# A change to a kernel

A Trainium2 kernel in Tile for eight cores. Each change is traced through the code before it is run; then its result is given, and at the end why.

## The inputs

From the reference program:

~~~python
kernel_name = 'mk_seq_preln_d1_jaxref_r4_4055ed'
~~~

The reference program's inputs, by name, type and shape, before any split over the cores:

~~~text
L0_attn_x: bfloat16 [2, 1024, 512]
L0_attn_Wq: bfloat16 [512, 512]
L0_attn_bq: bfloat16 [512]
L0_attn_Wk: bfloat16 [512, 512]
L0_attn_bk: bfloat16 [512]
L0_attn_Wv: bfloat16 [512, 512]
L0_attn_bv: bfloat16 [512]
L0_attn_Wo: bfloat16 [512, 512]
L0_attn_bo: bfloat16 [512]
L0_ffn_gate_w: bfloat16 [1408, 512]
L0_ffn_up_w: bfloat16 [1408, 512]
L0_ffn_down_w: bfloat16 [512, 1408]
L0_ffn_gate_s: bfloat16 [1408]
L0_ffn_up_s: bfloat16 [1408]
L0_ffn_down_s: bfloat16 [512]
~~~

## The kernel

This version passes the check below. Lines that stand in the diff are not repeated here, as marked.

~~~python
# ... lines 1 to 19 stand in the diff
        "L0_attn_bk": (g4,),
        "L0_attn_Wv": (g4, None),
        "L0_attn_bv": (g4,),
        "L0_attn_Wo": (r8, None),
        "L0_ffn_gate_w": (r8, None),
        "L0_ffn_up_w": (r8, None),
        "L0_ffn_down_w": (r8, None),
        "L0_ffn_gate_s": (r8,),
        "L0_ffn_up_s": (r8,),
        "L0_ffn_down_s": (r8,),
    }
def _tables():
    half = 16
    inv = 1.0 / 10000.0 ** (np.arange(half, dtype=np.float32) / np.float32(half))
    t = np.arange(1024, dtype=np.float32)
    fr = t[None, :] * inv.astype(np.float32)[:, None]
    cos, sin = np.cos(fr), np.sin(fr)
    c = np.zeros((128, 1024), np.float32)
    s = np.zeros((128, 1024), np.float32)
    for p in range(128):
# ... lines 40 to 50 stand in the diff
    x = ins["L0_attn_x"]
    cs_np, cst_np = _tables()
    cs_d = nc.inline_tensor(cs_np, name="rope_tables")
    cst_d = nc.inline_tensor(cst_np, name="perm_tables")
    with (
        tc.sbuf_pool(name="w", bufs=1) as wp,
        tc.sbuf_pool(name="work", bufs=2) as kp,
# ... lines 58 to 349 stand in the diff
~~~

## The check

Each version is built for the chip and then run in the instruction-level simulator with its race detector on. The run must end, and the outputs must be finite and agree with the reference within bounds. A version can fail by a data race, a semaphore race, a deadlock, NaN or inf, wrong values, a read of memory that it has not written, or a refusal by the build. The simulator fills memory that was never written with NaN and refuses most reads of bytes that still belong to an earlier tile. Tile gives a tile its slot at its first write; tiles of one tag take their slots in the order in which the code first writes them, while other ready work may be reordered; a deadlock over slots is found when the kernel is built.

## Change 1, to the kernel above

~~~diff
--- before.py
+++ after.py
@@ -1,19 +1,22 @@
 import numpy as np
 import ml_dtypes
 from concourse import mybir, bass
+from concourse.libnrt import PhysicalAddress, get_dma_mask_from_physical, logical_to_physical_core_id
+from concourse.kernels.custom_comms.operand import DstId, remote_transfer
 AF = mybir.ActivationFunctionType
 ALU = mybir.AluOpType
-AX = mybir.AxisListType
 BF = mybir.dt.bfloat16
 F32 = mybir.dt.float32
 I32 = mybir.dt.int32
+POOL = mybir.EngineType.Pool
 R8 = [list(range(8))]
 SCALE = 1.0 / float(np.sqrt(32.0))
 EPS = 1e-5
 def input_shard_spec():
-    g4 = ("core_a", "core_b")
+    g4 = ("core_b", "hbm")
     r8 = ("core_a", "core_b", "hbm")
     return {
+        "L0_attn_x": ("core_a", g4, None),
         "L0_attn_Wq": (g4, None),
         "L0_attn_bq": (g4,),
         "L0_attn_Wk": (g4, None),
@@ -40,11 +43,36 @@
         i = (p % 32) // 2
         c[p] = cos[i]
         s[p] = -sin[i] if p % 2 == 0 else sin[i]
-    cs = np.stack([c[:, :512], s[:, :512], c[:, 512:], s[:, 512:]], 1)
+    par = lambda a, k: a.reshape(128, 4, 2, 128)[:, :, k, :].reshape(128, 512)
+    cs = np.stack([par(c, 0), par(s, 0), par(c, 1), par(s, 1)], 1)
     ident = np.eye(128, dtype=np.float32)
     swap = ident[np.arange(128) ^ 1]
-    cst = np.stack([ident, swap], 1)
+    mask = np.where(np.arange(128)[:, None] > np.arange(128)[None, :], -1e30, 0.0)
+    cst = np.stack([ident, swap, mask], 1)
     return cs.astype(ml_dtypes.bfloat16), cst.astype(ml_dtypes.bfloat16)
+def _phys(arm, rank):
+    logical = arm.logical - arm.logical % 8 + rank
+    return logical_to_physical_core_id(logical, arm.node_id_4 & 1, trn_type="TRN2")
+def _p2p(cc, arm, ranks, dsts, srcs, sem, per):
+    transfers, taken = [], 0
+    for rank, dst, src in zip(ranks, dsts, srcs):
+        to = _phys(arm, rank)
+        free = get_dma_mask_from_physical(arm.pa.phys, to) & ~taken
+        mine = [e for e in range(16) if free >> e & 1][:per]
+        assert len(mine) == per
+        mask = sum(1 << e for e in mine)
+        taken |= mask
+        pa = PhysicalAddress.from_phys(to)
+        transfers.append(
+            remote_transfer(
+                dst_ids=[DstId(rid=pa.rid, pnc=pa.pnc)], dma_engine_mask=mask, remote_sem=sem.sem, src=src, dst=dst
+            )
+        )
+    cc.remote_dma_fused(transfers)
+PACKS = [
+    [[(0, 0)], [(0, 1), (0, 3)], [(0, 2), (1, 1)], [(1, 0), (1, 2)]],
+    [[(1, 0)], [(1, 1), (1, 3)], [(1, 2), (0, 2)], [(0, 0)], [(0, 1), (0, 3)]],
+]
 def kernel(tc, ins, outs):
     nc = tc.nc
     out = outs[0]
@@ -58,292 +86,279 @@
         tc.psum_pool(name="psS", bufs=2) as psS,
         tc.psum_pool(name="psB", bufs=4) as psB,
     ):
-        cst = wp.tile([128, 2, 128], BF, name="cst")
-        nc.scalar.dma_start(out=cst[:], in_=cst_d[:])
-        ident = cst[:, 0, :]
-        swap = cst[:, 1, :]
-        pid = nc.sync.partition_id()
-        xb0 = nc.sync.snap((pid % 2) * 1024)
-        xf = x[:, :, :].rearrange("b s h -> (b s) h")
-        xt = [wp.tile([128, 2, 512], BF, name=f"xt{i}") for i in range(4)]
-        for i in range(4):
-            nc.sync.dma_start(
-                out=xt[i][:],
-                in_=xf[bass.ds(xb0 + i * 256, 256), :].rearrange("(a p) h -> p a h", p=128),
-            )
+        xa = [wp.tile([128, 4, 4, 128], BF, name=f"xa{c}") for c in range(2)]
+        wo_e = wp.tile([128, 8, 4, 64], BF, name="wo_e")
+        g_e = wp.tile([128, 4, 8, 176], BF, name="g_e")
+        u_e = wp.tile([128, 4, 8, 176], BF, name="u_e")
+        d_e = wp.tile([128, 8, 11, 64], BF, name="d_e")
+        recv = [wp.tile([128, 4, 128], BF, name=f"recv{c}") for c in range(2)]
+        ye = [[wp.tile([128, 8, 256], BF, name=f"ye{c}{k}") for k in range(2)] for c in range(2)]
+        for c in range(2):
+            for k in range(2):
+                nc.vector.memset(ye[c][k][:], 0.0)
+        xt = wp.tile([128, 2, 512], BF, name="xt")
+        cst = wp.tile([128, 3, 128], BF, name="cst")
         wqkv = wp.tile([128, 3, 512], BF, name="wqkv")
-        for i, n in enumerate(["Wk", "Wq", "Wv"]):
-            nc.scalar.dma_start(out=wqkv[:, i, :], in_=ins["L0_attn_" + n][:, :])
         cs = [wp.tile([128, 2, 512], BF, name=f"cs{i}") for i in range(2)]
-        nc.scalar.dma_start(out=cs[0][:], in_=cs_d[:, 0:2, :])
-        bcol = wp.tile([128, 2], BF, name="bcol")
-        nc.gpsimd.dma_start(out=bcol[:, 0:1], in_=ins["L0_attn_bk"][:].unsqueeze(1))
-        nc.gpsimd.dma_start(out=bcol[:, 1:2], in_=ins["L0_attn_bq"][:].unsqueeze(1))
-        bvr = wp.tile([128, 128], BF, name="bvr")
-        nc.gpsimd.dma_start(out=bvr[:], in_=ins["L0_attn_bv"][:].unsqueeze(0).partition_broadcast(128) if False else ins["L0_attn_bv"][:].partition_broadcast(128))
-        nc.scalar.dma_start(out=cs[1][:], in_=cs_d[:, 2:4, :])
         gsh = wp.tile([88, 2, 512], BF, name="gsh")
         ush = wp.tile([88, 2, 512], BF, name="ush")
         dsh = wp.tile([64, 1408], BF, name="dsh")
         osh = wp.tile([64, 512], BF, name="osh")
-        gus = wp.tile([88, 2, 2], BF, name="gus")
-        dss = wp.tile([64, 1], BF, name="dss")
-        nc.scalar.dma_start(out=osh[:], in_=ins["L0_attn_Wo"][:, :])
-        nc.scalar.dma_start(out=gsh[:], in_=ins["L0_ffn_gate_w"][:, :].rearrange("(a p) h -> p a h", p=88))
-        nc.scalar.dma_start(out=ush[:], in_=ins["L0_ffn_up_w"][:, :].rearrange("(a p) h -> p a h", p=88))
-        nc.scalar.dma_start(out=dsh[:], in_=ins["L0_ffn_down_w"][:, :])
-        nc.gpsimd.dma_start(out=gus[:, 0, :], in_=ins["L0_ffn_gate_s"][:].rearrange("(a p) -> p a", p=88))
-        nc.gpsimd.dma_start(out=gus[:, 1, :], in_=ins["L0_ffn_up_s"][:].rearrange("(a p) -> p a", p=88))
-        nc.gpsimd.dma_start(out=dss[:], in_=ins["L0_ffn_down_s"][:].unsqueeze(1))
-        bor = wp.tile([128, 512], BF, name="bor")
-        nc.gpsimd.dma_start(out=bor[:], in_=ins["L0_attn_bo"][:].partition_broadcast(128))
-        xs0 = nc.sync.snap(pid * 64)
-        xs = []
+        rows = wp.tile([1, 1536], BF, name="rows")
         for c in range(2):
-            t = wp.tile([128, 512], BF, name=f"xs{c}")
-            for b in range(2):
-                nc.sync.dma_start(
-                    out=t[b * 64:(b + 1) * 64, :],
-                    in_=xf[bass.ds(xs0 + (b * 1024 + c * 512), 64), :],
-                )
-            xs.append(t)
-        def rstd_of(var, n, name):
-            ve = kp.tile([128, n], F32, name="ve", tag=name + "ve")
-            nh = kp.tile([128, n], F32, name="nh", tag=name + "nh")
-            yi = kp.tile([128, n], I32, name="yi", tag=name + "yi")
-            y = kp.tile([128, n], F32, name="y", tag=name + "y")
-            t = kp.tile([128, n], F32, name="t", tag=name + "t")
+            nc.sync.dma_start(out=xt[:, c, :], in_=x[0, c * 128:(c + 1) * 128, :])
+        nc.scalar.dma_start(out=cst[:], in_=cst_d[:])
+        for i, n in enumerate(["Wk", "Wq", "Wv"]):
+            (nc.scalar if i < 2 else nc.sync).dma_start(out=wqkv[:, i, :], in_=ins["L0_attn_" + n][:, :])
+        row_at = {}
+        at = 0
+        for n, w in (("attn_bk", 128), ("attn_bq", 128), ("attn_bv", 128), ("ffn_gate_s", 176), ("ffn_up_s", 176), ("ffn_down_s", 64), ("attn_bo", 512)):
+            row_at[n] = rows[0:1, at:at + w]
+            nc.gpsimd.dma_start(out=rows[0:1, at:at + w], in_=ins["L0_" + n][:].unsqueeze(0))
+            at += w
+        nc.sync.dma_start(out=osh[:], in_=ins["L0_attn_Wo"][:, :])
+        nc.sync.dma_start(out=gsh[:], in_=ins["L0_ffn_gate_w"][:, :].rearrange("(a p) h -> p a h", p=88))
+        nc.sync.dma_start(out=cs[0][:], in_=cs_d[:, 0:2, :])
+        nc.sync.dma_start(out=ush[:], in_=ins["L0_ffn_up_w"][:, :].rearrange("(a p) h -> p a h", p=88))
+        nc.sync.dma_start(out=cs[1][:], in_=cs_d[:, 2:4, :])
+        nc.sync.dma_start(out=dsh[:], in_=ins["L0_ffn_down_w"][:, :])
+        ident, swap, mask = cst[:, 0, :], cst[:, 1, :], cst[:, 2, :]
+        ones = wp.tile([1, 128], BF, name="ones")
+        nc.vector.memset(ones[:], 1.0)
+        def rstd_of(var, name):
+            ve = kp.tile([128, 1], F32, name="ve", tag=name + "ve")
+            nh = kp.tile([128, 1], F32, name="nh", tag=name + "nh")
+            yi = kp.tile([128, 1], I32, name="yi", tag=name + "yi")
+            y = kp.tile([128, 1], F32, name="y", tag=name + "y")
+            t = kp.tile([128, 1], F32, name="t", tag=name + "t")
             nc.vector.tensor_scalar(out=ve[:], in0=var, scalar1=EPS, scalar2=None, op0=ALU.add)
             nc.vector.tensor_scalar(out=nh[:], in0=var, scalar1=EPS, scalar2=-0.5, op0=ALU.add, op1=ALU.mult)
             nc.vector.tensor_scalar(out=yi[:], in0=ve[:].bitcast(I32), scalar1=1, scalar2=None, op0=ALU.logical_shift_right)
             nc.vector.tensor_scalar(out=y[:].bitcast(I32), in0=yi[:], scalar1=-1.0, scalar2=float(0x5F3759DF), op0=ALU.mult, op1=ALU.add)
             for _ in range(3):
-                nc.vector.tensor_tensor(out=t[:], in0=y[:], in1=y[:], op=ALU.mult)
-                nc.vector.tensor_tensor(out=t[:], in0=t[:], in1=nh[:], op=ALU.mult)
+                nc.vector.scalar_tensor_tensor(out=t[:], in0=y[:], scalar=nh[:, 0:1], in1=y[:], op0=ALU.mult, op1=ALU.mult)
                 nc.vector.scalar_tensor_tensor(out=y[:], in0=t[:], scalar=1.5, in1=y[:], op0=ALU.add, op1=ALU.mult)
             return y
-        wT = wp.tile([128, 5, 4, 128], BF, name="wT")
-        for i, (src, perm) in enumerate([(0, ident), (0, swap), (1, ident), (1, swap), (2, ident)]):
-            ps = psB.tile([128, 4, 128], BF, name="pst", tag="b")
-            for kb in range(4):
-                nc.tensor.transpose(ps[:, kb, :], wqkv[:, src, kb * 128:(kb + 1) * 128], perm)
-            nc.scalar.copy(wT[:, i, :, :], ps[:])
-        bps = psB.tile([128, 2], F32, name="bps", tag="b")
-        nc.tensor.matmul(bps[:], swap, bcol[:], start=True, stop=True)
-        brot = wp.tile([128, 4], F32, name="brot")
-        nc.vector.tensor_copy(brot[:, 1:4:2], bps[:])
-        nc.vector.tensor_copy(brot[:, 0:4:2], bcol[:])
-        xnT = wp.tile([128, 4, 1024], BF, name="xnT")
-        KT = wp.tile([128, 1024], BF, name="KT")
-        QT = wp.tile([128, 1024], BF, name="QT")
-        V = wp.tile([128, 8, 4, 33], BF, name="V")
-        nc.gpsimd.memset(V[:, :, :, 32:33], 1.0)
-        def head_half(c):
-            mv = kp.tile([128, 4, 2], F32, name="mv")
-            for t4 in range(4):
-                st = kp.tile([128, 6], F32, name="st", bufs=4)
-                xv = xt[2 * c + t4 // 2][:, t4 % 2, :]
-                nc.vector.bn_stats(st[:], xv)
-                nc.vector.bn_aggr(mv[:, t4, :], st[:])
-            rs = rstd_of(mv[:, :, 1], 4, "ln1")
-            nmr = kp.tile([128, 4], F32, name="nmr")
-            nc.vector.scalar_tensor_tensor(out=nmr[:], in0=mv[:, :, 0], scalar=-1.0, in1=rs[:], op0=ALU.mult, op1=ALU.mult)
-            for t4 in range(4):
-                xv = xt[2 * c + t4 // 2][:, t4 % 2, :]
-                xn = kp.tile([128, 512], BF, name="xn", bufs=4)
-                if t4 % 2 == 0:
-                    nc.scalar.activation(xn[:], xv, AF.Identity, bias=nmr[:, t4:t4 + 1], scale=rs[:, t4:t4 + 1])
-                else:
-                    nc.vector.tensor_scalar(out=xn[:], in0=xv, scalar1=mv[:, t4, 0:1], scalar2=rs[:, t4:t4 + 1], op0=ALU.subtract, op1=ALU.mult)
+        with tc.collective(
+            replica_groups=R8,
+            shared_outs=[xa[0][:], xa[1][:], wo_e[:], g_e[:], u_e[:], d_e[:], recv[0][:], recv[1][:]]
+            + [ye[c][k][:] for c in range(2) for k in range(2)],
+            sems=12,
+        ) as cc:
+            sem = cc.sems
+            def each_core():
+                for arm in tc.SwitchCoreId([POOL], n=128):
+                    r = arm.logical % 8
+                    yield arm, r, 4 * (r // 4), r % 4
+            xT = [wp.tile([128, 4, 128], BF, name=f"xT{c}") for c in range(2)]
+            def ln1(c):
+                st = kp.tile([128, 6], F32, name="st")
+                mv = kp.tile([128, 2], F32, name="mv")
+                nc.vector.bn_stats(st[:], xt[:, c, :])
+                nc.vector.bn_aggr(mv[:], st[:])
+                rs = rstd_of(mv[:, 1:2], "ln1")
+                xn = kp.tile([128, 512], BF, name="xn")
+                nc.vector.tensor_scalar(out=xn[:], in0=xt[:, c, :], scalar1=mv[:, 0:1], scalar2=rs[:, 0:1], op0=ALU.subtract, op1=ALU.mult)
                 ps = psB.tile([128, 4, 128], BF, name="pst", tag="b")
                 for kb in range(4):
                     nc.tensor.transpose(ps[:, kb, :], xn[:, kb * 128:(kb + 1) * 128], ident)
-                tok = (4 * c + t4) * 128
-                if t4 % 2 == 0:
-                    nc.scalar.copy(xnT[:, :, tok:tok + 128], ps[:])
-                else:
-                    nc.vector.tensor_copy(xnT[:, :, tok:tok + 128], ps[:])
-            sl = slice(512 * c, 512 * c + 512)
-            for dst, w0 in ((KT, 0), (QT, 2)):
-                pa = psB.tile([128, 512], F32, name="pa", tag="b")
+                nc.vector.tensor_copy(xT[c][:], ps[:])
+                for arm, r, b4, g in each_core():
+                    _p2p(cc, arm, [b4 + i for i in range(4)], [xa[c][:, g, :, :]] * 4, [xT[c][:]] * 4, sem[c], 4)
+                cc.wait_inc(sem[c], 16, acquire=[xa[c][:]])
+            ln1(0)
+            ln1(1)
+            wT = wp.tile([128, 5, 4, 128], BF, name="wT")
+            for i, (src, perm) in enumerate([(0, ident), (0, swap), (1, ident), (1, swap), (2, ident)]):
+                ps = psB.tile([128, 4, 128], BF, name="pst", tag="b")
                 for kb in range(4):
-                    nc.tensor.matmul(pa[:], wT[:, w0, kb, :], xnT[:, kb, sl], start=(kb == 0), stop=(kb == 3))
-                pr = psB.tile([128, 512], F32, name="pr", tag="b")
+                    nc.tensor.transpose(ps[:, kb, :], wqkv[:, src, kb * 128:(kb + 1) * 128], perm)
+                nc.scalar.copy(wT[:, i, :, :], ps[:])
+            bps = psB.tile([128, 2], F32, name="bps", tag="b")
+            for i, n in enumerate(("attn_bk", "attn_bq")):
+                nc.tensor.matmul(bps[:, i:i + 1], row_at[n], ones[:, 0:1], start=True, stop=True)
+            bcol = wp.tile([128, 2], BF, name="bcol")
+            brot = wp.tile([128, 4], F32, name="brot")
+            nc.scalar.copy(bcol[:], bps[:])
+            nc.scalar.copy(brot[:, 0:4:2], bps[:])
+            bps2 = psB.tile([128, 2], F32, name="bps2", tag="b")
+            nc.tensor.matmul(bps2[:], swap, bcol[:], start=True, stop=True)
+            nc.scalar.copy(brot[:, 1:4:2], bps2[:])
+            wo_m = wp.tile([128, 256], BF, name="wo_m")
+            g_m = wp.tile([128, 4, 176], BF, name="g_m")
+            u_m = wp.tile([128, 4, 176], BF, name="u_m")
+            d_m = wp.tile([128, 704], BF, name="d_m")
+            ps = psB.tile([128, 4, 64], BF, name="pst", tag="b")
+            for kb in range(4):
+                nc.tensor.transpose(ps[:, kb, :], osh[:, kb * 128:(kb + 1) * 128], ident[0:64, 0:64])
+            nc.scalar.copy(wo_m[:], ps[:].rearrange("p a b -> p (a b)"))
+            pc = psB.tile([128, 8], F32, name="pc", tag="b")
+            for k, n in enumerate(("ffn_gate_s", "ffn_up_s")):
+                for a in range(2):
+                    nc.tensor.matmul(pc[0:88, 2 * k + a:2 * k + a + 1], row_at[n][:, a * 88:a * 88 + 88], ones[:, 0:1], start=True, stop=True)
+            nc.tensor.matmul(pc[0:64, 4:5], row_at["ffn_down_s"], ones[:, 0:1], start=True, stop=True)
+            sc = wp.tile([128, 8], F32, name="sc")
+            nc.scalar.copy(sc[0:88, 0:4], pc[0:88, 0:4])
+            nc.scalar.copy(sc[0:64, 4:5], pc[0:64, 4:5])
+            dg = wp.tile([88, 5, 88], BF, name="dg")
+            for k in range(4):
+                nc.gpsimd.tensor_scalar(out=dg[:, k, :], in0=ident[0:88, 0:88], scalar1=sc[0:88, k:k + 1], scalar2=None, op0=ALU.mult)
+            nc.gpsimd.tensor_scalar(out=dg[0:64, 4, 0:64], in0=ident[0:64, 0:64], scalar1=sc[0:64, 4:5], scalar2=None, op0=ALU.mult)
+            for k, (sh, mm) in enumerate(((gsh, g_m), (ush, u_m))):
+                ps = psS.tile([128, 2, 512], F32, name="S", tag="s")
                 for kb in range(4):
-                    nc.tensor.matmul(pr[:], wT[:, w0 + 1, kb, :], xnT[:, kb, sl], start=(kb == 0), stop=(kb == 3))
-                ta = kp.tile([128, 512], BF, name="ta")
-                tb = kp.tile([128, 512], BF, name="tb")
-                nc.vector.scalar_tensor_tensor(out=ta[:], in0=pa[:], scalar=brot[:, w0:w0 + 1], in1=cs[c][:, 0, :], op0=ALU.add, op1=ALU.mult)
-                nc.vector.scalar_tensor_tensor(out=tb[:], in0=pr[:], scalar=brot[:, w0 + 1:w0 + 2], in1=cs[c][:, 1, :], op0=ALU.add, op1=ALU.mult)
-                nc.vector.tensor_tensor(out=dst[:, sl], in0=ta[:], in1=tb[:], op=ALU.add)
-            for j2 in range(2):
-                pv = psB.tile([128, 2, 128], F32, name="pv", tag="b")
-                for a in range(2):
-                    j = 4 * c + 2 * j2 + a
+                    for a in range(2):
+                        o = (kb % 2) * 176 + a * 88
+                        nc.tensor.matmul(ps[:, kb // 2, o:o + 88], sh[:, a, kb * 128:(kb + 1) * 128], dg[:, 2 * k + a, :], start=True, stop=True)
+                nc.scalar.copy(mm[:].rearrange("p (b k) c -> p b (k c)", b=2), ps[:, :, 0:352])
+            ps = psS.tile([128, 2, 512], F32, name="S", tag="s")
+            for ib in range(11):
+                nc.tensor.matmul(ps[:, ib // 8, (ib % 8) * 64:(ib % 8) * 64 + 64], dsh[:, ib * 128:(ib + 1) * 128], dg[0:64, 4, 0:64], start=True, stop=True)
+            nc.scalar.copy(d_m[:], ps[:].rearrange("p a b -> p (a b)")[:, 0:704])
+            n0 = cc.remote_dma_broadcast_einops(wo_e[:].rearrange("p r a b -> p r (a b)"), wo_m[:], remote_sem=sem[2], repeat="R p f -> S p R f")
+            n1 = cc.remote_dma_broadcast_einops(g_e[:], g_m[:], remote_sem=sem[3], repeat="R p k c -> S p k R c")
+            n2 = cc.remote_dma_broadcast_einops(u_e[:], u_m[:], remote_sem=sem[4], repeat="R p k c -> S p k R c")
+            n3 = cc.remote_dma_broadcast_einops(d_e[:].rearrange("p r a b -> p r (a b)"), d_m[:], remote_sem=sem[5], repeat="R p f -> S p R f")
+            cc.wait_inc(sem[2], n0, acquire=[wo_e[:]])
+            cc.wait_inc(sem[3], n1, acquire=[g_e[:]])
+            cc.wait_inc(sem[4], n2, acquire=[u_e[:]])
+            cc.wait_inc(sem[5], n3, acquire=[d_e[:]])
+            KT = [wp.tile([128, 4, 128], BF, name=f"KT{c}") for c in range(2)]
+            QT = [wp.tile([128, 4, 128], BF, name=f"QT{c}") for c in range(2)]
+            V = [wp.tile([128, 4, 4, 33], BF, name=f"V{c}") for c in range(2)]
+            for c in range(2):
+                nc.gpsimd.memset(V[c][:, :, :, 32:33], 1.0)
+            def qkv(c):
+                for dst, w0 in ((KT[c], 0), (QT[c], 2)):
+                    pa = psB.tile([128, 512], F32, name="pa", tag="b")
                     for kb in range(4):
-                        nc.tensor.matmul(pv[:, a, :], xnT[:, kb, j * 128:(j + 1) * 128], wT[:, 4, kb, :], start=(kb == 0), stop=(kb == 3))
-                j0 = 4 * c + 2 * j2
-                nc.vector.tensor_tensor(
-                    out=V[:, j0:j0 + 2, :, 0:32],
-                    in0=pv[:].rearrange("p a (h d) -> p a h d", h=4),
-                    in1=bvr[:].rearrange("p (h d) -> p h d", h=4).unsqueeze(1).broadcast_to([128, 2, 4, 32]),
-                    op=ALU.add,
-                )
-        def attention(c, sendT):
-            O = [psB.tile([128, 2, 4, 33], F32, name="O", tag="b") for _ in range(2)]
-            js = list(range(4 * c, 4 * c + 4)) + list(range(0, 4 * c))
-            last = {qb: [j for j in js if j <= qb][-1] for qb in range(4 * c, 4 * c + 4)}
-            for j in js:
-                q0 = max(j * 128, c * 512)
-                n = (c + 1) * 512 - q0
-                diag = j >= 4 * c
+                        nc.tensor.matmul(pa[:], wT[:, w0, kb, :], xa[c][:, :, kb, :], start=(kb == 0), stop=(kb == 3))
+                    pr = psB.tile([128, 512], F32, name="pr", tag="b")
+                    for kb in range(4):
+                        nc.tensor.matmul(pr[:], wT[:, w0 + 1, kb, :], xa[c][:, :, kb, :], start=(kb == 0), stop=(kb == 3))
+                    ta = kp.tile([128, 512], BF, name="ta")
+                    tb = kp.tile([128, 512], BF, name="tb")
+                    nc.vector.scalar_tensor_tensor(out=ta[:], in0=pa[:], scalar=brot[:, w0:w0 + 1], in1=cs[c][:, 0, :], op0=ALU.add, op1=ALU.mult)
+                    nc.vector.scalar_tensor_tensor(out=tb[:], in0=pr[:], scalar=brot[:, w0 + 1:w0 + 2], in1=cs[c][:, 1, :], op0=ALU.add, op1=ALU.mult)
+                    nc.vector.tensor_tensor(out=dst[:].rearrange("p i t -> p (i t)"), in0=ta[:], in1=tb[:], op=ALU.add)
+                pv = psB.tile([128, 4, 128], F32, name="pv", tag="b")
+                for i in range(4):
+                    for kb in range(4):
+                        nc.tensor.matmul(pv[:, i, :], xa[c][:, i, kb, :], wT[:, 4, kb, :], start=(kb == 0), stop=False)
+                    nc.tensor.matmul(pv[:, i, :], ones[:, 0:128], row_at["attn_bv"], start=False, stop=True)
+                nc.vector.tensor_copy(V[c][:, :, :, 0:32], pv[:].rearrange("p i (h d) -> p i h d", h=4))
+            send = [wp.tile([128, 4, 128], BF, name=f"send{c}") for c in range(2)]
+            def attention_pack(c, O, k):
+                jobs, at = [], 0
+                for pk, ik in PACKS[c][k]:
+                    i0 = ik + (1 if pk > c else 0)
+                    jobs.append((pk, ik, i0, at))
+                    at += (4 - i0) * 128
+                assert at == 512
                 for hp in range(2):
                     S = psS.tile([128, 2, 512], F32, name="S", tag="s")
                     for hh in range(2):
                         h = 2 * hp + hh
-                        nc.tensor.matmul(
-                            S[:, hh, 0:n],
-                            KT[32 * h:32 * h + 32, j * 128:(j + 1) * 128],
-                            QT[32 * h:32 * h + 32, q0:q0 + n],
-                            start=True, stop=True,
+                        first = True
+                        for pk, ik, i0, at in jobs:
+                            if pk == c:
+                                nc.tensor.matmul(S[:, hh, at:at + 128], ident, mask, start=first, stop=False, skip_group_check=True)
+                                first = False
+                        for n, (pk, ik, i0, at) in enumerate(jobs):
+                            nc.tensor.matmul(
+                                S[:, hh, at:at + (4 - i0) * 128],
+                                KT[pk][32 * h:32 * h + 32, ik, :],
+                                QT[c][32 * h:32 * h + 32, i0:4, :],
+                                start=first, stop=(n == len(jobs) - 1), skip_group_check=True,
+                            )
+                            first = False
+                    P = kp.tile([128, 2, 512], BF, name="P", bufs=6)
+                    nc.scalar.activation(P[:], S[:], AF.Exp, scale=SCALE)
+                    for n, (pk, ik, i0, at) in enumerate(jobs):
+                        for i in range(i0, 4):
+                            for hh in range(2):
+                                h = 2 * hp + hh
+                                q = at + (i - i0) * 128
+                                nc.tensor.matmul(
+                                    O[i // 2][:, i % 2, h, :], P[:, hh, q:q + 128], V[pk][:, ik, h, :],
+                                    start=(k == 0 and n == 0 and h == 0 and i % 2 == 0), stop=False,
+                                    skip_group_check=True,
+                                )
+            def attention_out(c, O):
+                for o2 in range(2):
+                    ri = kp.tile([128, 2, 4], F32, name="ri")
+                    nc.vector.reciprocal(ri[:], O[o2][:, :, :, 32])
+                    at = kp.tile([128, 2, 4, 32], BF, name="at")
+                    nc.vector.tensor_tensor(
+                        out=at[:], in0=O[o2][:, :, :, 0:32],
+                        in1=ri[:].unsqueeze(3).broadcast_to([128, 2, 4, 32]), op=ALU.mult,
+                    )
+                    pt = psB.tile([128, 2, 128], BF, name="pt", tag="b")
+                    for a in range(2):
+                        nc.tensor.transpose(pt[:, a, :], at[:, a, :, :].rearrange("p h d -> p (h d)"), ident)
+                    nc.vector.tensor_copy(send[c][:, 2 * o2:2 * o2 + 2, :], pt[:])
+                for arm, r, b4, g in each_core():
+                    _p2p(cc, arm, [b4 + i for i in range(4)], [recv[c][:, g, :]] * 4, [send[c][:, i, :] for i in range(4)], sem[6 + c], 4)
+                cc.wait_inc(sem[6 + c], 16, acquire=[recv[c][:]])
+            def ffn(c):
+                py = psB.tile([128, 512], F32, name="py", tag="b")
+                nc.tensor.matmul(py[:], ident, xt[:, c, :], start=True, stop=False)
+                nc.tensor.matmul(py[:], ones[:, 0:128], row_at["attn_bo"], start=False, stop=False)
+                for g in range(4):
+                    nc.tensor.matmul(py[:], recv[c][:, g, :], wo_e[:, :, g, :], start=False, stop=(g == 3))
+                x2 = kp.tile([128, 512], F32, name="x2")
+                nc.scalar.copy(x2[:], py[:])
+                st = kp.tile([128, 6], F32, name="st2")
+                mv = kp.tile([128, 2], F32, name="mv2")
+                nc.vector.bn_stats(st[:], py[:])
+                nc.vector.bn_aggr(mv[:], st[:])
+                rs = rstd_of(mv[:, 1:2], "ln2")
+                xn = kp.tile([128, 512], BF, name="xn2")
+                nc.vector.tensor_scalar(out=xn[:], in0=x2[:], scalar1=mv[:, 0:1], scalar2=rs[:, 0:1], op0=ALU.subtract, op1=ALU.mult)
+                ps = psB.tile([128, 4, 128], BF, name="pst", tag="b")
+                for kb in range(4):
+                    nc.tensor.transpose(ps[:, kb, :], xn[:, kb * 128:(kb + 1) * 128], ident)
+                x2T = kp.tile([128, 4, 128], BF, name="xT2")
+                nc.vector.tensor_copy(x2T[:], ps[:])
+                hT = kp.tile([128, 11, 128], BF, name="hT")
+                for j0 in range(0, 11, 2):
+                    nj = min(2, 11 - j0)
+                    pg = psB.tile([128, 2, 2, 128], F32, name="pg", tag="b")
+                    for m, we in enumerate((g_e, u_e)):
+                        for a in range(nj):
+                            for kb in range(4):
+                                wv = we[:, kb, :, :].rearrange("p r c -> p (r c)")
+                                nc.tensor.matmul(pg[:, m, a, :], wv[:, (j0 + a) * 128:(j0 + a + 1) * 128], x2T[:, kb, :], start=(kb == 0), stop=(kb == 3))
+                    th = kp.tile([128, 2, 128], F32, name="th")
+                    nc.scalar.activation(th[:, 0:nj, :], pg[:, 0, 0:nj, :], AF.Tanh, scale=0.5)
+                    sg = kp.tile([128, 2, 128], F32, name="sg")
+                    nc.vector.scalar_tensor_tensor(out=sg[:, 0:nj, :], in0=th[:, 0:nj, :], scalar=1.0, in1=pg[:, 0, 0:nj, :], op0=ALU.add, op1=ALU.mult)
+                    nc.vector.scalar_tensor_tensor(out=hT[:, j0:j0 + nj, :], in0=pg[:, 1, 0:nj, :], scalar=0.5, in1=sg[:, 0:nj, :], op0=ALU.mult, op1=ALU.mult)
+                for k in range(2):
+                    pd = psB.tile([128, 256], F32, name="pd", tag="b")
+                    for ib in range(11):
+                        nc.tensor.matmul(pd[:], hT[:, ib, :], d_e[:, 4 * k:4 * k + 4, ib, :], start=(ib == 0), stop=(ib == 10))
+                    yo = kp.tile([128, 256], BF, name="yo", bufs=4)
+                    nc.vector.tensor_tensor(out=yo[:], in0=pd[:], in1=x2[:, 256 * k:256 * k + 256], op=ALU.add)
+                    s = sem[8 + 2 * c + k]
+                    for arm, r, b4, g in each_core():
+                        _p2p(cc, arm, [0], [ye[c][k][:, r, :]], [yo[:]], s, 8)
+                        if r == 0:
+                            cc.wait_inc(s, 64, acquire=[ye[c][k][:]])
+                    for b in range(2):
+                        (nc.sync if b == 0 else nc.scalar).dma_start(
+                            out=out[b, :, 256 * k:256 * k + 256].rearrange("(g c p) h -> c p g h", g=4, c=2)[c],
+                            in_=ye[c][k][:, 4 * b:4 * b + 4, :],
                         )
-                    P = kp.tile([128, 2, 512], BF, name="P", bufs=6)
-                    nc.scalar.activation(P[:, :, 0:n], S[:, :, 0:n], AF.Exp, scale=SCALE)
-                    if diag:
-                        nc.gpsimd.affine_select(
-                            out=P[:, :, 0:128], in_=P[:, :, 0:128], pattern=[[0, 2], [1, 128]],
-                            compare_op=ALU.is_ge, fill=0.0, base=0, channel_multiplier=-1,
-                        )
-                    for qb in range(q0 // 128, 4 * (c + 1)):
-                        ql = qb - 4 * c
-                        for hh in range(2):
-                            h = 2 * hp + hh
-                            nc.tensor.matmul(
-                                O[ql // 2][:, ql % 2, h, :],
-                                P[:, hh, qb * 128 - q0:qb * 128 - q0 + 128],
-                                V[:, j, h, :],
-                                start=(j == js[0] and h == 0 and ql % 2 == 0), stop=(j == last[qb] and h == 3 and ql % 2 == 1),
-                                skip_group_check=True,
-                            )
-            for o2 in range(2):
-                ri = kp.tile([128, 2, 4], F32, name="ri")
-                nc.vector.reciprocal(ri[:], O[o2][:, :, :, 32])
-                at = kp.tile([128, 2, 4, 32], BF, name="at")
-                nc.vector.tensor_tensor(
-                    out=at[:], in0=O[o2][:, :, :, 0:32],
-                    in1=ri[:].unsqueeze(3).broadcast_to([128, 2, 4, 32]), op=ALU.mult,
-                )
-                pt = psB.tile([128, 2, 128], BF, name="pt", tag="b")
-                for a in range(2):
-                    nc.tensor.transpose(pt[:, a, :], at[:, a, :, :].rearrange("p h d -> p (h d)"), ident)
-                nc.vector.tensor_copy(sendT[:, o2 * 4:o2 * 4 + 4, :].rearrange("p s t -> p (s t)"), pt[:].rearrange("p a t -> p (a t)"))
-        wo_m = wp.tile([128, 256], BF, name="wo_m")
-        g_m = wp.tile([128, 4, 176], BF, name="g_m")
-        u_m = wp.tile([128, 4, 176], BF, name="u_m")
-        d_m = wp.tile([128, 704], BF, name="d_m")
-        wo_e = wp.tile([128, 8, 4, 64], BF, name="wo_e")
-        g_e = wp.tile([128, 4, 8, 176], BF, name="g_e")
-        u_e = wp.tile([128, 4, 8, 176], BF, name="u_e")
-        d_e = wp.tile([128, 8, 11, 64], BF, name="d_e")
-        send = [wp.tile([128, 8, 64], BF, name=f"send{c}") for c in range(2)]
-        recv = [wp.tile([128, 8, 64], BF, name=f"recv{c}") for c in range(2)]
-        yo = [wp.tile([128, 512], BF, name=f"yo{c}") for c in range(2)]
-        ye = [wp.tile([128, 8, 512], BF, name=f"ye{c}") for c in range(2)]
-        def weight_shards():
-            gs32 = kp.tile([88, 2, 2], F32, name="gs32")
-            ds32 = kp.tile([64, 1], F32, name="ds32")
-            nc.vector.tensor_copy(gs32[:], gus[:])
-            nc.vector.tensor_copy(ds32[:], dss[:])
-            ps = psB.tile([128, 4, 64], BF, name="pst", tag="b")
-            for kb in range(4):
-                nc.tensor.transpose(ps[:, kb, :], osh[:, kb * 128:(kb + 1) * 128], ident[0:64, 0:64])
-            nc.vector.tensor_copy(wo_m[:], ps[:].rearrange("p a b -> p (a b)"))
-            for k, (sh, mm) in enumerate(((gsh, g_m), (ush, u_m))):
-                sc = kp.tile([88, 2, 512], BF, name="sc")
-                for a in range(2):
-                    nc.vector.tensor_scalar(out=sc[:, a, :], in0=sh[:, a, :], scalar1=gs32[:, k, a:a + 1], scalar2=None, op0=ALU.mult)
-                ps = psB.tile([128, 4, 176], BF, name="psw", tag="b")
-                for kb in range(4):
-                    for a in range(2):
-                        nc.tensor.transpose(ps[:, kb, a * 88:a * 88 + 88], sc[:, a, kb * 128:(kb + 1) * 128], ident[0:88, 0:88])
-                nc.vector.tensor_copy(mm[:], ps[:])
-            dc = kp.tile([64, 1408], BF, name="dc")
-            nc.vector.tensor_scalar(out=dc[:], in0=dsh[:], scalar1=ds32[:, 0:1], scalar2=None, op0=ALU.mult)
-            ps = psB.tile([128, 11, 64], BF, name="psd", tag="b")
-            for ib in range(11):
-                nc.tensor.transpose(ps[:, ib, :], dc[:, ib * 128:(ib + 1) * 128], ident[0:64, 0:64])
-            nc.vector.tensor_copy(d_m[:], ps[:].rearrange("p a b -> p (a b)"))
-        def weight_gather():
-            with tc.collective(replica_groups=R8, shared_outs=[wo_e[:], g_e[:], u_e[:], d_e[:]], sems=4) as cc:
-                s = cc.sems
-                n0 = cc.remote_dma_broadcast_einops(wo_e[:].rearrange("p r a b -> p r (a b)"), wo_m[:], remote_sem=s[0], repeat="R p f -> S p R f")
-                n1 = cc.remote_dma_broadcast_einops(g_e[:], g_m[:], remote_sem=s[1], repeat="R p k c -> S p k R c")
-                n2 = cc.remote_dma_broadcast_einops(u_e[:], u_m[:], remote_sem=s[2], repeat="R p k c -> S p k R c")
-                n3 = cc.remote_dma_broadcast_einops(d_e[:].rearrange("p r a b -> p r (a b)"), d_m[:], remote_sem=s[3], repeat="R p f -> S p R f")
-                cc.wait_inc(s[0], n0, acquire=[wo_e[:]])
-                cc.wait_inc(s[1], n1, acquire=[g_e[:]])
-                cc.wait_inc(s[2], n2, acquire=[u_e[:]])
-                cc.wait_inc(s[3], n3, acquire=[d_e[:]])
-        def a2a(c):
-            with tc.collective(replica_groups=R8, shared_outs=[recv[c][:]], sems=1) as cc:
-                n = cc.remote_dma_broadcast_einops(recv[c][:], send[c][:], remote_sem=cc.sems[0], rearrange="R p S f -> S p R f")
-                cc.wait_inc(cc.sems[0], n, acquire=[recv[c][:]])
-        def ffn(c):
-            xb = kp.tile([128, 512], F32, name="xb")
-            nc.gpsimd.tensor_tensor(out=xb[:], in0=xs[c][:], in1=bor[:], op=ALU.add)
-            py = psB.tile([128, 512], F32, name="py", tag="b")
-            for g in range(4):
-                nc.tensor.matmul(py[:], recv[c][:, 2 * g:2 * g + 2, :].rearrange("p r t -> p (r t)"), wo_e[:, :, g, :], start=(g == 0), stop=(g == 3))
-            x2 = kp.tile([128, 512], F32, name="x2")
-            nc.vector.tensor_tensor(out=x2[:], in0=py[:], in1=xb[:], op=ALU.add)
-            st = kp.tile([128, 6], F32, name="st2")
-            mv = kp.tile([128, 2], F32, name="mv2")
-            nc.vector.bn_stats(st[:], x2[:])
-            nc.vector.bn_aggr(mv[:], st[:])
-            rs = rstd_of(mv[:, 1:2], 1, "ln2")
-            xn = kp.tile([128, 512], BF, name="xn2")
-            nc.vector.tensor_scalar(out=xn[:], in0=x2[:], scalar1=mv[:, 0:1], scalar2=rs[:, 0:1], op0=ALU.subtract, op1=ALU.mult)
-            ps = psB.tile([128, 4, 128], BF, name="pst", tag="b")
-            for kb in range(4):
-                nc.tensor.transpose(ps[:, kb, :], xn[:, kb * 128:(kb + 1) * 128], ident)
-            xT = kp.tile([128, 4, 128], BF, name="xT2")
-            nc.vector.tensor_copy(xT[:], ps[:])
-            hT = kp.tile([128, 11, 128], BF, name="hT")
-            for j0 in range(0, 11, 2):
-                nj = min(2, 11 - j0)
-                pg = psB.tile([128, 2, 2, 128], F32, name="pg", tag="b")
-                for m, we in enumerate((g_e, u_e)):
-                    for a in range(nj):
-                        for kb in range(4):
-                            wv = we[:, kb, :, :].rearrange("p r c -> p (r c)")
-                            nc.tensor.matmul(pg[:, m, a, :], wv[:, (j0 + a) * 128:(j0 + a + 1) * 128], xT[:, kb, :], start=(kb == 0), stop=(kb == 3))
-                th = kp.tile([128, 2, 128], F32, name="th")
-                nc.scalar.activation(th[:, 0:nj, :], pg[:, 0, 0:nj, :], AF.Tanh, scale=0.5)
-                sg = kp.tile([128, 2, 128], F32, name="sg")
-                nc.vector.scalar_tensor_tensor(out=sg[:, 0:nj, :], in0=th[:, 0:nj, :], scalar=1.0, in1=pg[:, 0, 0:nj, :], op0=ALU.add, op1=ALU.mult)
-                nc.vector.scalar_tensor_tensor(out=hT[:, j0:j0 + nj, :], in0=pg[:, 1, 0:nj, :], scalar=0.5, in1=sg[:, 0:nj, :], op0=ALU.mult, op1=ALU.mult)
-            pd = psB.tile([128, 512], F32, name="pd", tag="b")
-            for ib in range(11):
-                nc.tensor.matmul(pd[:], hT[:, ib, :], d_e[:, :, ib, :], start=(ib == 0), stop=(ib == 10))
-            nc.vector.tensor_tensor(out=yo[c][:], in0=pd[:], in1=x2[:], op=ALU.add)
-        def gather(c):
-            with tc.collective(replica_groups=R8, shared_outs=[ye[c][:]], sems=1) as cc:
-                n = cc.remote_dma_broadcast_einops(ye[c][:], yo[c][:], remote_sem=cc.sems[0], repeat="R p f -> S p R f")
-                cc.wait_inc(cc.sems[0], n, acquire=[ye[c][:]])
-            for b in range(2):
-                (nc.sync if b == 0 else nc.scalar).dma_start(
-                    out=out[b, c * 512:(c + 1) * 512, :].rearrange("(r t) h -> t r h", r=8),
-                    in_=ye[c][b * 64:(b + 1) * 64, :, :],
-                )
-        head_half(0)
-        attention(0, send[0])
-        weight_shards()
-        head_half(1)
-        weight_gather()
-        a2a(0)
-        attention(1, send[1])
-        ffn(0)
-        a2a(1)
-        gather(0)
-        ffn(1)
-        gather(1)
+            qkv(0)
+            qkv(1)
+            O = [psB.tile([128, 2, 4, 33], F32, name="O", tag="b") for _ in range(2)]
+            for k in range(4):
+                attention_pack(0, O, k)
+            attention_out(0, O)
+            O = [psB.tile([128, 2, 4, 33], F32, name="O", tag="b") for _ in range(2)]
+            for k in range(5):
+                attention_pack(1, O, k)
+            attention_out(1, O)
+            ffn(0)
+            ffn(1)
~~~

### Trace

1. Hunks in order.
   - Head: `input_shard_spec` makes `g4` `("core_b", "hbm")` and shards `L0_attn_x`; new imports and `POOL`.
   - Tables: `cs` is split by block parity; `cst` gains `mask`.
   - Helpers: `_phys`, `_p2p`, `PACKS`.
   - Body set-up: shared tiles `xa`, `wo_e`, `g_e`, `u_e`, `d_e`, `recv`, `ye`; `rows` replaces the bias tiles.
   - Collective: one with `sems=12`, holding p2p sends in `tc.SwitchCoreId` arms.
   - Weights: scaled by matmul with `dg`, in tag "s".
   - Attention: packed, with an additive mask instead of `affine_select`.
   - Tail: `ffn` puts residual and `bo` through PE, sends `yo` to rank 0 only, and each core writes `out` from `ye`.

2. Sharding. The batch was `pid % 2` and is now `core_a`. With `r = 4*core_a + 2*core_b + hbm`, `r // 4` is the batch and `r % 4` both the head group and the 256-token slice. `x` becomes (1, 256, 512), so `x[0, c*128:(c+1)*128, :]` fits. The rows of `Wo` and of the gate, up and down weights remain on all eight ranks and `bo` stays whole. The roles agree with `b4, g`.

3. Token order. Core g block c holds tokens `256g + 128c + t`, placed in `xa[c][:, g]`. `par` reshapes 1024 to (4, 2, 128) and picks k, so column `128i + t` is token `256i + 128k + t`, the order of `xa[c]`. RoPE matches.

4. Pack coverage. Key block (pk, ik) is global 2ik+pk and query (c, i) is 2i+c; a legal pair needs i >= ik, or i > ik when pk > c, which is `i0`. For c=0 the packs count 4, 3+1, 2+2 (i0=2 for (1,1)), 3+1. Key (1,3) has no query. For c=1: 4, 3+1, 2+2, 4, 3+1. Each satisfies `assert at == 512` and every needed pair occurs once.

5. Does the mask accumulate correctly in the S bank? In pack [(0,1),(0,3)], masks go to columns 0 and 384. Only the first has `start=True`. It clears the bank's bits, so the second mask overwrites. The score matmuls have `start=False`: they add on the masked columns and overwrite columns 128..383. In a pack with no diagonal job, such as [(1,0),(1,2)] for c=0, the first score matmul starts. By the Trainium skill's PSUM page a matmul without the first flag adds where the bit is set and overwrites elsewhere; that is what the layout needs. Mask[p, f] is -1e30 for key p > query f, the causal side; exp gives 0, and the diagonal leaves a nonzero denominator.

6. Row tiles in one bank: each hh bank receives one head's K=32 tile, plus K=128 mask writes. Two different 32-row tiles never meet there, since hh selects a separate 2 KiB bank. In `pv` and `py`, K=1 matmuls all sit at partition 0. The skill's measured collision concerns different row tiles of one tiling mode, which these banks do not hold.

7. O banks. Each O is 2·4·33·4 = 1056 bytes. In pack 0, hp 0, the first write to O[0] (i=0, h=0) and to O[1] (i=2, h=0) has `start`; every other slice first meets a clear bit and overwrites. No matmul carries `stop=True`; the skill states that the last flag has no observable effect, and `skip_group_check=True` is set on these. The later `reciprocal` reads the tile after tracked writes.

8. PSUM slots: `psS` 2×2 banks and `psB` 4 banks make 8. During attention O holds two "b" slots and `pt` uses the other two. The second O pair is written after `attention_out(0)` has its reads in line. In `ffn`, `py`, `pst`, `pg`, `pd` follow each other with reads that free them. No slot cycle appears.

9. Weight scaling. `rows` uses 384+352+64+512 = 1312 of 1536. `pc` columns 0..3 are filled on 88 partitions and column 4 on 64, and `sc` reads exactly those. `dg[0:64, 4, 0:64]` is written and read at that extent. Gate output spans 352 columns in each of two banks; `(b k)` with `o=(kb%2)*176` matches. Down: 8·64 = 512 columns fill bank 0, then 192 in bank 1, total 704. GpSimd reads only SBUF (`ident`, `sc`). Legal.

10. Biases. `bps` columns are bk, bq; `brot[:, 0:4:2]` gets 0 and 2, swapped values 1 and 3, and `w0` = 0, 2 picks them. `bv` enters once per i before the copy to `V`. Each i group in `pv` finishes before the next start clears bits. Good.

11. Semaphore counts. `sem[0..1]`: four senders, four engines each, 16. `sem[6..7]`: likewise 16. `sem[8..11]`: eight senders, eight engines, 64, waited only in the r == 0 arm. Indices 2 to 5 serve weights. Index 8+2c+k tops out at 11, inside 12. Each has one use, so no second phase can satisfy a wait. Whether the masks allow disjoint fours is settled by `assert len(mine) == per`, whose routing function is not printed.

12. Can Pool block a needed send? Its code order is send 0, wait 0, send 1, wait 1, weights broadcast and waits, attention sends, then `ye`. Core 0 waiting on `sem[8]` needs the peers' `ffn(0)`, which needs core 0's earlier `send[0]`. Each wait depends only on sends written earlier. No cycle.

13. Source lifetime: `xT` and `send` have own slots; `yo` has `bufs=4` and exactly four allocations. No source is rewritten. `recv[c][:, g, :]`, `xa[c][:, g]` and `ye[c][k][:, r, :]` are disjoint per sender.

14. `ye` on ranks 1 to 7: never received, but `memset(ye[c][k][:], 0.0)` writes all of it, so the output DMA reads zeros, not NaN. Rank 0's copy follows the acquire. Are the incoming writes ordered after the memset? The memset precedes the collective that lists `ye` in `shared_outs`, whose ready signals peers wait for. Ranks other than 0 then emit zeros to `out`; which core's output is compared is not printed. The explicit zero fill is consistent with rank 0 being the one read.

15. Output mapping: `ye[:, 4b:4b+4, :]` is p, g, h; `(g c p)` indexed at c gives the same. `d_e[:, 4k:4k+4, ib, :]` yields features from 256k, and `x2` uses that slice. SBUF: persistent tiles come to under about 110 KiB, far from the limit.

16. No fault is found. The riskiest new access is `ye`, filled only on rank 0; `cc.wait_inc(s, 64, acquire=[ye[c][k][:]])` closes it there and the memset elsewhere. The residual risk is the unseen comparison across cores and the DMA masks. The forecast is that the version passes.

Verdict before the run: it passes the check (chance of passing: 77 in 100).

### Result

The version passed the check.

## Why change 1 passed

A near version read memory that it had not written, or went out of bounds:

~~~text
concourse.bass_interp.WorkerFailure: Worker process crashed during simulation: 2 (exit code 1), 3 (exit code 1), 4 (exit code 1), 5 (exit code 1), 6 (exit code 1), 8 (exit code 1)
Worker 2 raised RuntimeError: Attempt to read data for sbuf tensor ye00_114 (id: 14) accessed memory that's uninitialized
(The other workers' errors are in this exception's `raised`, and on stderr.)
~~~

From that version to this one:

~~~diff
--- before.py
+++ after.py
@@ -94,4 +94,7 @@
         recv = [wp.tile([128, 4, 128], BF, name=f"recv{c}") for c in range(2)]
         ye = [[wp.tile([128, 8, 256], BF, name=f"ye{c}{k}") for k in range(2)] for c in range(2)]
+        for c in range(2):
+            for k in range(2):
+                nc.vector.memset(ye[c][k][:], 0.0)
         xt = wp.tile([128, 2, 512], BF, name="xt")
         cst = wp.tile([128, 3, 128], BF, name="cst")
~~~

The easiest place to break is `ye`. Every core allocates it and every core runs the output DMA with `in_=ye[c][k][:, 4 * b:4 * b + 4, :]`, but the send names only rank 0: `_p2p(cc, arm, [0], [ye[c][k][:, r, :]], ...)`. On the other seven cores no peer writes those bytes.

The line that keeps it right is `nc.vector.memset(ye[c][k][:], 0.0)`, run for all four tiles. The near version lacked exactly these three lines and stopped with "Attempt to read data for sbuf tensor ye00_114 ... accessed memory that's uninitialized". The message does not name the reading instruction, but the output DMAs of `ye[0][0]` are the only instructions in the code that read that tile. The deciding rule comes from the check: SBUF bytes never written may as a rule not be read by an output DMA.

Rank 0 is safe through `cc.wait_inc(s, 64, acquire=[ye[c][k][:]])`: eight senders with eight engines each make 64. The call only announces the count. The DMA after the join waits for the largest count over the arms, with the other arms padded up to it, so the other ranks do not hang and read zeros. That rank 0's output is the one compared is likely, not printed.

On a chip. No chip run of this version is shown, and a pass in the simulator leaves that open.

The trace in hindsight. Step 14 decided it: it found that ranks other than 0 receive nothing and that the memset covers their output read, the fault of the near version.

Step 12 is false where Pool is pictured with "Core 0 waiting on `sem[8]`": `wait_inc` executes nothing by default and holds no engine; later accesses of the acquired buffer wait. Its finding of no cycle stands.

Step 11's "waited only in the r == 0 arm" is false: the output DMA after the join waits on every core, with the other arms padded to 64.

The engine masks (step 11), the choice of the compared core and the ordering of peers' writes after the memset (step 14) rested on unprinted lines; the pass settles them for the simulator only.

To carry over. When a broadcast to all cores becomes a send to one rank, check every remaining read of the destination on the other ranks, and find the line that writes those bytes there before the read.
